# A change to a kernel

A Trainium2 kernel in Tile for eight cores. Each change is traced through the code before it is run; then its result is given, and at the end why.

## The inputs

From the reference program:

~~~python
kernel_name = 'mk_adj_resnorm_d1_adj_r2_eda5fe'
~~~

The reference program's inputs, by name, type and shape, before any split over the cores:

~~~text
x: bfloat16 [64, 128, 512]
adj: bfloat16 [64, 128, 128]
L0_gnn_n2e_q_w: bfloat16 [512, 512]
L0_gnn_n2e_q_b: bfloat16 [512]
L0_gnn_n2e_k_w: bfloat16 [512, 512]
L0_gnn_n2e_k_b: bfloat16 [512]
L0_gnn_n2e_v_w: bfloat16 [512, 512]
L0_gnn_n2e_v_b: bfloat16 [512]
L0_gnn_e2n_q_w: bfloat16 [512, 512]
L0_gnn_e2n_q_b: bfloat16 [512]
L0_gnn_e2n_k_w: bfloat16 [512, 512]
L0_gnn_e2n_k_b: bfloat16 [512]
L0_gnn_e2n_v_w: bfloat16 [512, 512]
L0_gnn_e2n_v_b: bfloat16 [512]
L0_gnn_norm1_g: bfloat16 [512]
L0_gnn_norm1_b: bfloat16 [512]
L0_gnn_norm2_g: bfloat16 [512]
L0_gnn_norm2_b: bfloat16 [512]
L0_gnn_norm3_g: bfloat16 [512]
L0_gnn_norm3_b: bfloat16 [512]
L0_gnn_ffn_w1: bfloat16 [2048, 512]
L0_gnn_ffn_b1: bfloat16 [2048]
L0_gnn_ffn_w2: bfloat16 [512, 2048]
L0_gnn_ffn_b2: bfloat16 [512]
~~~

## The kernel

This version passes the check below.

~~~python
from concourse import mybir
import concourse.bass as bass
import concourse.replica_groups as rg
from concourse.libnrt import PhysicalAddress
from concourse.masks import make_identity
BF = mybir.dt.bfloat16
F32 = mybir.dt.float32
ACT = mybir.ActivationFunctionType
OP = mybir.AluOpType
AX = mybir.AxisListType
ADD_MIN = None
NG = 8
P = 128
D = 512
H = 8
EPS = 1e-5
NEG = -1e30
def input_shard_spec():
    ax = ("core_a", "core_b", "hbm")
    pre = "L0_gnn_"
    spec = {"x": (ax, None, None), "adj": (ax, None, None)}
    for nme in ("e2n_q_w", "e2n_k_w", "e2n_v_w"):
        spec[pre + nme] = (ax[:2], ax[2])
    spec[pre + "ffn_w1"] = (ax, None)
    spec[pre + "ffn_w2"] = (None, ax)
    spec[pre + "ffn_b1"] = (ax,)
    return spec
def kernel(tc, ins, outs):
    nc = tc.nc
    out = outs[0][:]
    W = {k[len("L0_gnn_"):]: v[:] for k, v in ins.items() if k.startswith("L0_gnn_")}
    x, adj = ins["x"][:], ins["adj"][:]
    import contextlib
    es = contextlib.ExitStack()
    with es:
        const = es.enter_context(tc.sbuf_pool(name="const", bufs=1))
        wp = es.enter_context(tc.sbuf_pool(name="wp", bufs=1))
        stg = es.enter_context(tc.sbuf_pool(name="stg", bufs=1))
        act = es.enter_context(tc.sbuf_pool(name="act", bufs=2))
        att = es.enter_context(tc.sbuf_pool(name="att", bufs=2))
        sml = es.enter_context(tc.sbuf_pool(name="sml", bufs=4))
        ps_s = es.enter_context(tc.psum_pool(name="ps_s", bufs=4))
        ps_t = es.enter_context(tc.psum_pool(name="ps_t", bufs=2))
        ps_m = es.enter_context(tc.psum_pool(name="ps_m", bufs=2))
        dram = es.enter_context(tc.tile_pool(name="dram", bufs=1, space=bass.MemoryType.DRAM))
        idb = const.tile([P, P], BF, name="idb")
        make_identity(nc, idb[:])
        warm = const.tile([P, 1], F32, name="warm")
        nc.vector.memset(warm[:], 0.0)
        epst = const.tile([P, 1], F32, name="epst")
        nc.vector.memset(epst[:], EPS)
        mhalf = const.tile([P, 1], F32, name="mhalf")
        nc.gpsimd.memset(mhalf[:], -0.5)
        xn = const.tile([P, NG, D], BF, name="xn")
        xr = x.rearrange("g p f -> p g f")
        stage = act.tile([P, 16, D], BF, name="stage", tag="hT", bufs=1)
        def load_w(ap, eng, k):
            t = stage[:, k * 4:k * 4 + 4, :]
            eng.dma_start(out=t, in_=ap)
            return t
        def wsrc(name):
            return W[name].rearrange("(c p) i -> p c i", p=P)
        rowsA = ["n2e_q_b", "n2e_k_b"]
        rowsB = ["e2n_q_b", "e2n_k_b", "norm1_g", "norm1_b", "norm2_g", "norm2_b", "ffn_b1"]
        NA, NR = 8, 4 * 6 + 2 + 8
        NB = NR - NA
        vrowA = const.tile([NA, P], BF, name="vrowA")
        vrowB = att.tile([P, 4, P], BF, name="vrowB", tag="bb", bufs=1)[0:NB, 0, :]
        col = {}
        def load_rows(names, t, r0, base, eng):
            for nme in names:
                n = W[nme].shape[0] // P
                eng.dma_start(out=t[r0 - base:r0 - base + n, :], in_=W[nme].rearrange("(c p) -> c p", p=P))
                col[nme] = r0
                r0 += n
        bc = {}
        def load_bc(nme):
            t = const.tile([P, D], BF, name="bc_" + nme)
            nc.sync.dma_start(out=t[:], in_=W[nme].unsqueeze(0).to_broadcast([P, D]))
            bc[nme] = t
        wn = {}
        nc.sync.dma_start(out=xn[:, 0:2, :], in_=xr[:, 0:2, :])
        wn["n2e_q_w"] = load_w(wsrc("n2e_q_w"), nc.scalar, 0)
        load_rows(rowsA, vrowA, 0, 0, nc.sync)
        nc.sync.dma_start(out=xn[:, 2:4, :], in_=xr[:, 2:4, :])
        wn["n2e_k_w"] = load_w(wsrc("n2e_k_w"), nc.scalar, 1)
        sE = stg.tile([P, 3, 256], BF, name="sE")
        s1 = stage[:, 12:14, :]
        s2 = stage[:, 14:16, :].rearrange("p a (b f) -> p (a b) f", f=256)
        for k, nme in enumerate(("e2n_k_w", "e2n_v_w", "e2n_q_w")):
            nc.scalar.dma_start(out=sE[:, k, :], in_=W[nme])
        adn = const.tile([P, NG, P], BF, name="adn")
        nc.scalar.dma_start(out=adn[:], in_=adj.rearrange("g p f -> p g f"))
        load_rows(rowsB, vrowB, NA, NA, nc.gpsimd)
        wn["n2e_v_w"] = load_w(wsrc("n2e_v_w"), nc.sync, 2)
        nc.sync.dma_start(out=s1, in_=W["ffn_w1"].rearrange("(c p) i -> p c i", p=P))
        nc.sync.dma_start(out=s2, in_=W["ffn_w2"].rearrange("(c p) f -> p c f", p=P))
        load_bc("n2e_v_b")
        nc.sync.dma_start(out=xn[:, 4:8, :], in_=xr[:, 4:8, :])
        for nme in ["e2n_v_b", "norm2_g", "norm2_b", "ffn_b2", "norm3_g", "norm3_b"]:
            load_bc(nme)
        PE, DVE, SCA, POOL = (mybir.EngineType.PE, mybir.EngineType.DVE, mybir.EngineType.Activation, mybir.EngineType.Pool)
        evi = [0]
        def evac(dst, src):
            evi[0] += 1
            if evi[0] % 3 == 0:
                nc.scalar.activation(dst, src, ACT.Copy)
            else:
                nc.vector.tensor_copy(dst, src)
        vcol = const.tile([P, NR], F32, name="vcol")
        vcolb = const.tile([P, NR], BF, name="vcolb")
        def do_vcol(vrow, r0, n):
            pt = ps_t.tile([P, 8, P], BF, name="tp", tag="tp")
            nc.tensor.transpose(pt[:, 0, 0:n], vrow, idb[0:n, 0:n])
            nc.vector.tensor_copy(vcol[:, r0:r0 + n], pt[:, 0, 0:n])
            nc.vector.tensor_copy(vcolb[:, r0:r0 + n], pt[:, 0, 0:n])
        def vc(nme, c):
            k = col[nme] + c
            return vcol[:, k:k + 1]
        wT = {}
        for nme in ["n2e_q_w", "n2e_k_w", "n2e_v_w"]:
            wT[nme] = wp.tile([P, 4, D], BF, name="T_" + nme)
        WE, WF = 768, 2052
        mineE = wp.tile([P, WE], BF, name="mineE")
        mineF = wp.tile([P, WF], BF, name="mineF")
        allE = wp.tile([P, 8, WE], BF, name="allE")
        allF = wp.tile([P, 8, WF], BF, name="allF")
        def w1_lhs(ic, f):
            return allF[:, f // 2, ic * 256 + (f % 2) * P:ic * 256 + (f % 2) * P + P]
        def w2_rhs(f):
            return allF[:, f // 2, 1024 + (f % 2) * D:1024 + (f % 2) * D + D]
        def k2_lhs(ic, oc):
            return allE[:, 2 * oc + ic // 2, (ic % 2) * 384:(ic % 2) * 384 + P]
        def v2_rhs(ic):
            return allE[:, ic // 2::2, (ic % 2) * 384 + P:(ic % 2) * 384 + 256]
        def q2_lhs(ic, oc):
            return allE[:, 2 * oc + ic // 2, (ic % 2) * 384 + 256:(ic % 2) * 384 + 384]
        def n2e_lhs(nme):
            return lambda ic, oc: wT[nme][:, ic, oc * P:(oc + 1) * P]
        xT = [const.tile([P, 4, D], BF, name=f"xT{h}") for h in range(2)]
        mB = const.tile([P, NG, P], BF, name="mB")
        mBT = const.tile([P, NG, P], BF, name="mBT")
        r3 = const.tile([P, NG, D], BF, name="r3")
        b1c = const.tile([P, 16], F32, name="b1c")
        k2b = const.tile([P, 4], F32, name="k2b")
        v2b = const.tile([P, D], F32, name="v2b")
        cb2 = const.tile([P, D], BF, name="cb2")
        qT = [act.tile([P, 4, D], BF, name="qT", tag="qT") for h in range(2)]
        kT = [act.tile([P, 4, D], BF, name="kT", tag="kT") for h in range(2)]
        q2T = [act.tile([P, 4, D], BF, name="q2T", tag="q2T") for h in range(2)]
        k2T = [act.tile([P, 4, D], BF, name="k2T", tag="k2T") for h in range(2)]
        n1T = [act.tile([P, 4, D], BF, name="n1T", tag="n1T") for h in range(2)]
        n2T = [act.tile([P, 4, D], BF, name="n2T", tag="n2T") for h in range(2)]
        def tw_units(t, dst):
            def one(i2):
                pt = ps_t.tile([P, 2, 4, P], BF, name="tp", tag="tp")
                for k in range(2):
                    for oc in range(4):
                        ic = i2 * 2 + k
                        nc.tensor.transpose(pt[:, k, oc, :], t[:, oc, ic * P:(ic + 1) * P], idb[:])
                evac(dst[:, i2 * 2:i2 * 2 + 2, :], pt[:].rearrange("p k o f -> p k (o f)"))
            return [lambda i2=i2: one(i2) for i2 in range(2)]
        def xT_units(h):
            def one(g):
                pt = ps_t.tile([P, 4, 2, P], BF, name="tp", tag="tp")
                for k in range(2):
                    for c in range(4):
                        nc.tensor.transpose(pt[:, c, k, :], xn[:, h * 4 + g + k, c * P:(c + 1) * P], idb[:])
                evac(xT[h][:, :, g * P:(g + 2) * P], pt[:].rearrange("p c k f -> p c (k f)"))
            return [lambda g=g: one(g) for g in (0, 2)]
        def do_masks():
            nc.vector.tensor_scalar(out=mB[:], in0=adn[:], scalar1=0.0, scalar2=NEG, op0=OP.is_le, op1=OP.mult)
            pt = ps_t.tile([P, NG, P], BF, name="tp", tag="tp")
            for g in range(NG):
                nc.tensor.transpose(pt[:, g, :], mB[:, g, :], idb[:])
            nc.vector.tensor_copy(mBT[:], pt[:])
        def proj_units(dst, wt, src, bias, pr):
            ts = slice(pr * 256, pr * 256 + 256)
            def one(o2):
                pm = ps_m.tile([P, 2, 256], F32, name="mm", tag="mm")
                for k in range(2):
                    for ic in range(4):
                        nc.tensor.matmul(pm[:, k, :], lhsT=wt(ic, o2 * 2 + k), rhs=src[:, ic, ts],
                                         start=(ic == 0), stop=(ic == 3))
                for k in range(2):
                    nc.scalar.activation(dst[:, o2 * 2 + k, ts], pm[:, k, :], ACT.Identity, bias=bias(o2 * 2 + k))
            return [lambda o2=o2: one(o2) for o2 in range(2)]
        def e2n_bias():
            b0 = col["norm1_b"]
            bb = att.tile([P, 4, P], BF, name="bb", tag="bb", bufs=1)
            nc.gpsimd.tensor_copy(out=bb[:], in_=vcolb[:, b0:b0 + 4].unsqueeze(2).to_broadcast([P, 4, P]))
            pm = ps_m.tile([P, D], F32, name="mm", tag="mm")
            for oc in range(4):
                for ic in range(4):
                    nc.tensor.matmul(pm[:, oc:oc + 1], lhsT=k2_lhs(ic, oc), rhs=vcolb[:, b0 + ic:b0 + ic + 1],
                                     start=(ic == 0), stop=(ic == 3))
            kb = col["e2n_k_b"]
            nc.vector.tensor_tensor(out=k2b[:], in0=pm[:, 0:4], in1=vcol[:, kb:kb + 4], op=OP.add)
            pm = ps_m.tile([P, D], F32, name="mm", tag="mm")
            for ic in range(4):
                nc.tensor.matmul(pm[:], lhsT=bb[:, ic, :], rhs=v2_rhs(ic), start=(ic == 0), stop=(ic == 3))
            nc.vector.tensor_tensor(out=v2b[:], in0=pm[:], in1=bc["e2n_v_b"][:], op=OP.add)
        def e2n_gain(ic):
            kv = allE[:, ic // 2::2, (ic % 2) * 384:(ic % 2) * 384 + 256]
            nc.vector.tensor_scalar(out=kv, in0=kv, scalar1=vc("norm1_g", ic), scalar2=None, op0=OP.mult)
        def prep_E():
            pt = ps_t.tile([P, 8, P], BF, name="tp", tag="tp")
            for j in range(2):
                for k in range(3):
                    nc.tensor.transpose(pt[:, 3 * j + k, :], sE[:, k, j * P:(j + 1) * P], idb[:])
            nc.vector.tensor_copy(mineE[:], pt[:, 0:6, :].rearrange("p a b -> p (a b)"))
        def prep_F():
            pt = ps_t.tile([P, 4, 2, P], BF, name="tp", tag="tp")
            for ic in range(4):
                for c in range(2):
                    nc.tensor.transpose(pt[:, ic, c, :], s1[:, c, ic * P:(ic + 1) * P], idb[:])
            raw = att.tile([P, 4, 256], BF, name="raw", tag="w")
            nc.vector.tensor_copy(raw[:], pt[:].rearrange("p a c f -> p a (c f)"))
            pt = ps_t.tile([P, 2, 4, P], BF, name="tp", tag="tp")
            for c in range(2):
                for oc in range(4):
                    nc.tensor.transpose(pt[:, c, oc, :], s2[:, oc, c * P:(c + 1) * P], idb[:])
            nc.scalar.activation(mineF[:, 1024:2048], pt[:].rearrange("p c o f -> p (c o f)"), ACT.Copy)
            b0, kb = col["norm2_b"], col["ffn_b1"]
            pm = ps_m.tile([P, D], F32, name="mm", tag="mm")
            for c in range(2):
                for ic in range(4):
                    nc.tensor.matmul(pm[:, c:c + 1], lhsT=raw[:, ic, c * P:(c + 1) * P],
                                     rhs=vcolb[:, b0 + ic:b0 + ic + 1], start=(ic == 0), stop=(ic == 3))
            b1 = sml.tile([P, 2], F32, name="b1", tag="b1")
            nc.vector.tensor_tensor(out=b1[:], in0=pm[:, 0:2], in1=vcol[:, kb:kb + 2], op=OP.add)
            nc.vector.tensor_copy(mineF[:, 2048:2050], b1[:])
            nc.vector.tensor_tensor(out=mineF[:, 2050:2052], in0=b1[:], in1=mineF[:, 2048:2050], op=OP.subtract)
            for ic in range(4):
                nc.vector.tensor_scalar(out=mineF[:, ic * 256:(ic + 1) * 256], in0=raw[:, ic, :],
                                        scalar1=vc("norm2_g", ic), scalar2=None, op0=OP.mult)
        class Att:
            def __init__(self, kind, g):
                self.kind, self.g = kind, g
                self.hf, self.gi = divmod(g, 4)
                self.ts = slice(self.gi * P, (self.gi + 1) * P)
                if kind == 1:
                    self.q, self.k, self.mask, self.wv, self.src = qT[self.hf], kT[self.hf], mBT, (lambda ic: wT["n2e_v_w"][:, ic, :]), xT[self.hf]
                else:
                    self.q, self.k, self.mask, self.wv, self.src = q2T[self.hf], k2T[self.hf], mB, v2_rhs, n1T[self.hf]
            def scores(self):
                self.sc = [ps_s.tile([P, 4, P], F32, name="sc", tag="sc") for _ in range(2)]
                self.nmx = sml.tile([P, H], F32, name="nmx", tag="nmx")
                self.sm = sml.tile([P, H], F32, name="sm", tag="sm")
                for a in range(2):
                    r = slice(64 * a, 64 * a + 64)
                    for c in range(4):
                        nc.tensor.matmul(self.sc[a][:, c, :], lhsT=self.q[r, c, self.ts], rhs=self.k[r, c, self.ts],
                                         start=True, stop=True)
            def maskmax(self, half):
                for c in (2 * half, 2 * half + 1):
                    for a in range(2):
                        h = 2 * c + a
                        nc.vector.tensor_tensor_reduce(out=self.sc[a][:, c, :], in0=self.sc[a][:, c, :],
                                                       in1=self.mask[:, self.g, :], scale=-0.125, scalar=3e38,
                                                       op0=OP.add, op1=OP.min, accum_out=self.nmx[:, h:h + 1])
            def vproj(self):
                self.v = att.tile([P, D], BF, name="v", tag="v", bufs=3)
                pm = ps_m.tile([P, D], F32, name="mm", tag="mm")
                for ic in range(4):
                    nc.tensor.matmul(pm[:], lhsT=self.src[:, ic, self.ts], rhs=self.wv(ic),
                                     start=(ic == 0), stop=(ic == 3))
                nc.scalar.activation(self.v[:], pm[:], ACT.Copy)
            def exp(self, a):
                if a == 0:
                    self.w = att.tile([P, 2, 4, P], BF, name="w", tag="w")
                for c in range(4):
                    h = 2 * c + a
                    nc.scalar.activation(self.w[:, a, c, :], self.sc[a][:, c, :], ACT.Exp, bias=self.nmx[:, h:h + 1],
                                         scale=-1.0, accum_out=self.sm[:, h:h + 1])
            def wtrans(self):
                self.pt = ps_t.tile([P, 2, 4, P], BF, name="tp", tag="tp")
                for a in range(2):
                    for c in range(4):
                        nc.tensor.transpose(self.pt[:, a, c, :], self.w[:, a, c, :], idb[:])
            def wevac(self):
                self.wt = att.tile([P, 2, 4, P], BF, name="wt", tag="wt")
                nc.vector.tensor_copy(self.wt[:], self.pt[:])
                self.rs = sml.tile([P, H], F32, name="rs", tag="rs")
                nc.vector.reciprocal(self.rs[:], self.sm[:])
            def av(self):
                self.pav = ps_m.tile([P, H, 64], F32, name="av", tag="mm")
                for h in range(H):
                    nc.tensor.matmul(self.pav[:, h, :], lhsT=self.wt[:, h % 2, h // 2, :],
                                     rhs=self.v[:, h * 64:(h + 1) * 64], start=True, stop=True)
            def zmul(self):
                self.z = att.tile([P, D], F32, name="z", tag="z")
                nc.vector.tensor_tensor(out=self.z[:].rearrange("p (h d) -> p h d", h=H), in0=self.pav[:],
                                        in1=self.rs[:].unsqueeze(2).to_broadcast([P, H, 64]), op=OP.mult)
            def xv(self):
                g = self.g
                if self.kind == 1:
                    self.xvt = r3[:, g, :]
                    nc.gpsimd.tensor_tensor(out=self.xvt, in0=xn[:, g, :], in1=bc["n2e_v_b"][:], op=OP.add)
                else:
                    t = att.tile([P, D], BF, name="xv", tag="xb")
                    self.xvt = t[:]
                    nc.gpsimd.tensor_tensor(out=self.xvt, in0=xn[:, g, :], in1=v2b[:], op=OP.add)
            def resid(self):
                nc.gpsimd.tensor_tensor(out=self.z[:], in0=self.z[:], in1=self.xvt, op=OP.add)
            def bn(self):
                self.mv = sml.tile([P, 2], F32, name="mv", tag="mv")
                self.rstd = sml.tile([P, 1], F32, name="rstd", tag="rstd")
                ln_stats(self.z[:], self.mv, self.rstd)
            def apply(self):
                self.n = att.tile([P, D], BF, name="n1", tag="n1")
                nc.vector.tensor_scalar(out=self.n[:], in0=self.z[:], scalar1=self.mv[:, 0:1], scalar2=self.rstd[:],
                                        op0=OP.subtract, op1=OP.mult)
            def to_T(self):
                self.pt2 = ps_t.tile([P, 4, P], BF, name="tp", tag="tp")
                for c in range(4):
                    nc.tensor.transpose(self.pt2[:, c, :], self.n[:, c * P:(c + 1) * P], idb[:])
            def Tevac(self):
                dst = (n1T if self.kind == 1 else n2T)[self.hf]
                nc.vector.tensor_copy(dst[:, :, self.ts], self.pt2[:])
            def mk_r3(self):
                if self.kind == 2:
                    g = self.g
                    nc.gpsimd.tensor_tensor(out=r3[:, g, :], in0=self.n[:], in1=bc["norm2_g"][:], op=OP.mult)
                    nc.gpsimd.tensor_tensor(out=r3[:, g, :], in0=r3[:, g, :], in1=cb2[:], op=OP.add)
        def ln_stats_act(z, mv, rstd):
            st = sml.tile([P, 6], F32, name="st", tag="st")
            nc.vector.bn_stats(st[:], z)
            nc.vector.bn_aggr(mv[:], st[:])
            sd = sml.tile([P, 1], F32, name="sd", tag="sd")
            nc.scalar.activation(sd[:], mv[:, 1:2], ACT.Sqrt, bias=epst[:])
            return sd
        def ln_stats(z, mv, rstd):
            st = sml.tile([P, 6], F32, name="st", tag="st")
            nc.vector.bn_stats(st[:], z)
            nc.vector.bn_aggr(mv[:], st[:])
            nc.gpsimd.tensor_scalar(out=rstd[:], in0=mv[:, 1:2], scalar1=EPS, scalar2=None, op0=OP.add)
            nc.gpsimd.tensor_tensor(out=rstd[:], in0=rstd[:], in1=mhalf[:], op=OP.pow)
        def ln(z, dst):
            mv = sml.tile([P, 2], F32, name="mv", tag="mv")
            rstd = sml.tile([P, 1], F32, name="rstd", tag="rstd")
            ln_stats(z, mv, rstd)
            nc.vector.tensor_scalar(out=dst, in0=z, scalar1=mv[:, 0:1], scalar2=rstd[:], op0=OP.subtract, op1=OP.mult)
        def run(units):
            for u in units:
                u()
        fq = []
        def fill(n):
            for _ in range(n):
                if fq:
                    fq.pop(0)()
        order = [(1, g) for g in range(NG)] + [(2, g) for g in range(NG)]
        jobs = [Att(k, g) for k, g in order]
        def J(i):
            return jobs[i] if 0 <= i < len(jobs) else None
        hTs = [None, None]
        def ffn1_units(hf):
            hTs[hf] = act.tile([P, 16, D], BF, name="hT", tag="hT", bufs=1)
            def one(f):
                pm = ps_m.tile([P, D], F32, name="mm", tag="mm")
                for ic in range(4):
                    nc.tensor.matmul(pm[:], lhsT=w1_lhs(ic, f), rhs=n2T[hf][:, ic, :],
                                     start=(ic == 0), stop=(ic == 3))
                nc.scalar.activation(hTs[hf][:, f, :], pm[:], ACT.Gelu, bias=b1c[:, f:f + 1])
            return [lambda f=f: one(f) for f in range(16)]
        zf = [None] * NG
        def ffn2_units(g, pool, tag, ident):
            hf, gi = divmod(g, 4)
            st = {}
            def piece(q):
                if q == 0:
                    st["pm"] = pool.tile([P, D], F32, name="y", tag=tag)
                    if ident:
                        nc.tensor.matmul(st["pm"][:], lhsT=idb[:], rhs=r3[:, g, :], start=True, stop=False)
                for f in range(q * 4, q * 4 + 4):
                    nc.tensor.matmul(st["pm"][:], lhsT=hTs[hf][:, f, gi * P:(gi + 1) * P], rhs=w2_rhs(f),
                                     start=(f == 0 and not ident), stop=(f == 15))
                if q == 3 and ident:
                    zf[g] = st["pm"]
                elif q == 3:
                    zf[g] = att.tile([P, D], F32, name="zf", tag="zf", bufs=4)
                    nc.vector.tensor_tensor(out=zf[g][:], in0=st["pm"][:], in1=r3[:, g, :], op=OP.add)
            return [lambda q=q: piece(q) for q in range(4)]
        def slot(t, f1=1, f2=1, before_v=()):
            a, b, c, d = J(t), J(t - 1), J(t - 2), J(t - 3)
            if a:
                a.scores()
            if b:
                b.exp(0)
                b.exp(1)
            if a:
                a.maskmax(0)
            if c:
                c.av()
                c.zmul()
                c.xv()
                c.resid()
            if d:
                d.apply()
                d.mk_r3()
            run(before_v)
            if a:
                a.maskmax(1)
                a.vproj()
            fill(f1)
            if c:
                c.bn()
            if d:
                d.to_T()
                d.Tevac()
            if b:
                b.wtrans()
                b.wevac()
            fill(f2)
        def xb(g):
            nc.vector.tensor_tensor(out=xn[:, g, :], in0=xn[:, g, :], in1=bc["norm3_b"][:], op=OP.add)
        class Fin:
            def __init__(self, g):
                self.g = g
            def s1(self):
                g = self.g
                self.mv = sml.tile([P, 2], F32, name="mv", tag="mv")
                self.rstd = sml.tile([P, 1], F32, name="rstd", tag="rstd")
                if g < 4:
                    ln_stats(zf[g][:], self.mv, self.rstd)
                else:
                    self.sd = ln_stats_act(zf[g][:], self.mv, self.rstd)
            def s2(self):
                g = self.g
                n3 = att.tile([P, D], BF, name="n3", tag="n1")
                nc.vector.scalar_tensor_tensor(out=n3[:], in0=zf[g][:], scalar=self.mv[:, 0:1], in1=bc["norm3_g"][:],
                                               op0=OP.subtract, op1=OP.mult)
                if g >= 4:
                    nc.vector.reciprocal(self.rstd[:], self.sd[:])
                self.t = att.tile([P, D], BF, name="t", tag="t")
                nc.vector.scalar_tensor_tensor(out=self.t[:], in0=n3[:], scalar=self.rstd[:], in1=xn[:, g, :],
                                               op0=OP.mult, op1=OP.add)
                self.mv2 = sml.tile([P, 2], F32, name="mv2", tag="mv2")
                self.rstd2 = sml.tile([P, 1], F32, name="rstd2", tag="rstd2")
                if g < 4:
                    ln_stats(self.t[:], self.mv2, self.rstd2)
                else:
                    self.sd2 = ln_stats_act(self.t[:], self.mv2, self.rstd2)
            def s3(self):
                if self.g >= 4:
                    nc.vector.reciprocal(self.rstd2[:], self.sd2[:])
                nc.vector.tensor_scalar(out=r3[:, self.g, :], in0=self.t[:], scalar1=self.mv2[:, 0:1],
                                        scalar2=self.rstd2[:], op0=OP.subtract, op1=OP.mult)
            def s4(self):
                g = self.g
                y = r3[:, g, :]
                for arm in tc.SwitchCoreId([mybir.EngineType.Pool, mybir.EngineType.SP], n=128):
                    lg = arm.logical
                    r = lg % 8
                    base = lg - r
                    root = PhysicalAddress.from_phys(rg.logical_to_physical_core_id(base, arm.node_id_4), node_id=arm.node_id_4)
                    if r == 0:
                        nc.sync.dma_start(out=out[g], in_=y)
                        if g == 0:
                            cc.wait_entry_barrier(synchronizes=[recv[g][:]])
                        tot = 0
                        for k in range(1, 8):
                            ph = rg.logical_to_physical_core_id(base + k, arm.node_id_4)
                            tot += bin(rg.get_dma_mask_from_physical(ph, root.phys)).count("1")
                        cc.wait_inc(cc.sems[g], tot, acquire=[recv[g][:]])
                        dst = out.rearrange("(r g) p f -> r g p f", g=NG)[1:8, g]
                        nc.sync.dma_start(out=dst, in_=recv[g][:])
                    else:
                        cc.remote_dma(recv[g][r - 1], y, remote_sem=cc.sems[g], pid=root.pnc, routing_id=root.rid,
                                      dma_engine_mask=rg.get_dma_mask_from_physical(arm.pa.phys, root.phys))
        recv = [dram.tile([7, P, D], BF, name=f"recv{g}") for g in range(NG)]
        with tc.collective(replica_groups=[list(range(8))], shared_outs=[allE[:], allF[:]] + [r[:] for r in recv],
                           sems=NG + 2) as cc, tc.manual_schedule(engines={PE, DVE, SCA, POOL}):
            def qk(p):
                h, pr = divmod(p, 2)
                return (proj_units(qT[h], n2e_lhs("n2e_q_w"), xT[h], lambda c: vc("n2e_q_b", c), pr)
                        + proj_units(kT[h], n2e_lhs("n2e_k_w"), xT[h], lambda c: vc("n2e_k_b", c), pr))
            def qk2(p):
                h, pr = divmod(p, 2)
                return (proj_units(q2T[h], q2_lhs, xT[h], lambda c: vc("e2n_q_b", c), pr)
                        + proj_units(k2T[h], k2_lhs, n1T[h], lambda c: k2b[:, c:c + 1], pr))
            nc.scalar.activation(warm[:], warm[:], ACT.Exp)
            run(xT_units(0)[:1])
            run(tw_units(wn["n2e_q_w"], wT["n2e_q_w"]))
            do_vcol(vrowA[:], 0, NA)
            run(xT_units(0)[1:])
            run(tw_units(wn["n2e_k_w"], wT["n2e_k_w"]))
            u = qk(0)
            run(u[:2])
            do_masks()
            run(u[2:])
            prep_E()
            inc = cc.remote_dma_broadcast_einops(allE[:], mineE[:], remote_sem=cc.sems[NG], repeat="R p f -> S p R f")
            cc.wait_inc(cc.sems[NG], inc, acquire=[allE[:]])
            run(tw_units(wn["n2e_v_w"], wT["n2e_v_w"]))
            fq += qk(1)
            slot(0, 1, 2)
            do_vcol(vrowB, NA, NB)
            prep_F()
            inc = cc.remote_dma_broadcast_einops(allF[:], mineF[:], remote_sem=cc.sems[NG + 1], repeat="R p f -> S p R f")
            cc.wait_inc(cc.sems[NG + 1], inc, acquire=[allF[:]])
            fq += xT_units(1) + qk(2)
            slot(1, 1, 2)
            nc.gpsimd.tensor_tensor(out=cb2[:], in0=bc["norm2_b"][:], in1=bc["ffn_b2"][:], op=OP.add)
            e2n_bias()
            slot(2, 1, 2)
            e2n_gain(0)
            e2n_gain(1)
            fq += qk(3)
            slot(3, 1, 1)
            e2n_gain(2)
            slot(4)
            e2n_gain(3)
            slot(5, 1, 0)
            for p in range(4):
                fq += qk2(p)
                fill(1)
                slot(6 + 2 * p)
                slot(7 + 2 * p, 1, 0)
            slot(14)
            nc.vector.tensor_tensor(out=b1c[:].rearrange("p (r c) -> p r c", c=2), in0=allF[:, :, 2048:2050],
                                    in1=allF[:, :, 2050:2052], op=OP.add)
            fq += ffn1_units(0)
            fill(99)
            for g in range(4):
                xb(g)
                fq += ffn2_units(g, ps_m, "mm", False)
            fin = [Fin(g) for g in range(NG)]
            slot(15, 1, 2)
            slot(16, 1, 3)
            fin[0].s1()
            slot(17, 1, 3)
            fin[0].s2()
            fin[1].s1()
            slot(18, 5, 0)
            fin[0].s3()
            fin[0].s4()
            fin[1].s2()
            hu = ffn1_units(1)
            run(hu[:3])
            fin[2].s1()
            fin[1].s3()
            fin[1].s4()
            fin[2].s2()
            fin[3].s1()
            run(hu[3:6])
            fin[2].s3()
            fin[2].s4()
            fin[3].s2()
            run(hu[6:9])
            fin[3].s3()
            fin[3].s4()
            for g in range(4, NG):
                xb(g)
            run(hu[9:])
            for g in range(4, NG):
                run(ffn2_units(g, ps_s, "sc", True))
                fin[g].s1()
                fin[g].s2()
                fin[g].s3()
                fin[g].s4()
~~~

## The check

Each version is built for the chip and then run in the instruction-level simulator with its race detector on. The run must end, and the outputs must be finite and agree with the reference within bounds. A version can fail by a data race, a semaphore race, a deadlock, NaN or inf, wrong values, a read of memory that it has not written, or a refusal by the build. The simulator fills memory that was never written with NaN and refuses most reads of bytes that still belong to an earlier tile. Tile gives a tile its slot at its first write; tiles of one tag take their slots in the order in which the code first writes them, while other ready work may be reordered; a deadlock over slots is found when the kernel is built.

## Change 1, to the kernel above

~~~diff
--- before.py
+++ after.py
@@ -41,12 +41,15 @@
         sml = es.enter_context(tc.sbuf_pool(name="sml", bufs=4))
         ps_s = es.enter_context(tc.psum_pool(name="ps_s", bufs=4))
         ps_t = es.enter_context(tc.psum_pool(name="ps_t", bufs=2))
-        ps_m = es.enter_context(tc.psum_pool(name="ps_m", bufs=2))
+        ps_b = es.enter_context(tc.psum_pool(name="ps_b", bufs=1))
+        ps_m = es.enter_context(tc.psum_pool(name="ps_m", bufs=1))
         dram = es.enter_context(tc.tile_pool(name="dram", bufs=1, space=bass.MemoryType.DRAM))
         idb = const.tile([P, P], BF, name="idb")
         make_identity(nc, idb[:])
         warm = const.tile([P, 1], F32, name="warm")
         nc.vector.memset(warm[:], 0.0)
+        wz = const.tile([P, D], BF, name="wz")
+        nc.vector.memset(wz[:], 0.0)
         epst = const.tile([P, 1], F32, name="epst")
         nc.vector.memset(epst[:], EPS)
         mhalf = const.tile([P, 1], F32, name="mhalf")
@@ -54,10 +57,6 @@
         xn = const.tile([P, NG, D], BF, name="xn")
         xr = x.rearrange("g p f -> p g f")
         stage = act.tile([P, 16, D], BF, name="stage", tag="hT", bufs=1)
-        def load_w(ap, eng, k):
-            t = stage[:, k * 4:k * 4 + 4, :]
-            eng.dma_start(out=t, in_=ap)
-            return t
         def wsrc(name):
             return W[name].rearrange("(c p) i -> p c i", p=P)
         rowsA = ["n2e_q_b", "n2e_k_b"]
@@ -78,12 +77,16 @@
             t = const.tile([P, D], BF, name="bc_" + nme)
             nc.sync.dma_start(out=t[:], in_=W[nme].unsqueeze(0).to_broadcast([P, D]))
             bc[nme] = t
-        wn = {}
+        def load_half(nme, k, h, eng):
+            eng.dma_start(out=stage[:, k * 4:k * 4 + 4, h * 256:h * 256 + 256], in_=wsrc(nme)[:, :, h * 256:h * 256 + 256])
+        wn = {nme: stage[:, k * 4:k * 4 + 4, :] for k, nme in enumerate(("n2e_q_w", "n2e_k_w", "n2e_v_w"))}
+        load_half("n2e_q_w", 0, 0, nc.scalar)
         nc.sync.dma_start(out=xn[:, 0:2, :], in_=xr[:, 0:2, :])
-        wn["n2e_q_w"] = load_w(wsrc("n2e_q_w"), nc.scalar, 0)
+        load_half("n2e_q_w", 0, 1, nc.scalar)
+        load_half("n2e_k_w", 1, 0, nc.sync)
         load_rows(rowsA, vrowA, 0, 0, nc.sync)
+        load_half("n2e_k_w", 1, 1, nc.scalar)
         nc.sync.dma_start(out=xn[:, 2:4, :], in_=xr[:, 2:4, :])
-        wn["n2e_k_w"] = load_w(wsrc("n2e_k_w"), nc.scalar, 1)
         sE = stg.tile([P, 3, 256], BF, name="sE")
         s1 = stage[:, 12:14, :]
         s2 = stage[:, 14:16, :].rearrange("p a (b f) -> p (a b) f", f=256)
@@ -92,7 +95,8 @@
         adn = const.tile([P, NG, P], BF, name="adn")
         nc.scalar.dma_start(out=adn[:], in_=adj.rearrange("g p f -> p g f"))
         load_rows(rowsB, vrowB, NA, NA, nc.gpsimd)
-        wn["n2e_v_w"] = load_w(wsrc("n2e_v_w"), nc.sync, 2)
+        load_half("n2e_v_w", 2, 0, nc.sync)
+        load_half("n2e_v_w", 2, 1, nc.sync)
         nc.sync.dma_start(out=s1, in_=W["ffn_w1"].rearrange("(c p) i -> p c i", p=P))
         nc.sync.dma_start(out=s2, in_=W["ffn_w2"].rearrange("(c p) f -> p c f", p=P))
         load_bc("n2e_v_b")
@@ -107,6 +111,11 @@
                 nc.scalar.activation(dst, src, ACT.Copy)
             else:
                 nc.vector.tensor_copy(dst, src)
+        mmb = ps_m.tile([P, 2, 256], F32, name="mmb")
+        mmi = [0]
+        def half_bank():
+            mmi[0] ^= 1
+            return mmb[:, mmi[0], :]
         vcol = const.tile([P, NR], F32, name="vcol")
         vcolb = const.tile([P, NR], BF, name="vcolb")
         def do_vcol(vrow, r0, n):
@@ -176,27 +185,24 @@
             nc.vector.tensor_copy(mBT[:], pt[:])
         def proj_units(dst, wt, src, bias, pr):
             ts = slice(pr * 256, pr * 256 + 256)
-            def one(o2):
-                pm = ps_m.tile([P, 2, 256], F32, name="mm", tag="mm")
-                for k in range(2):
-                    for ic in range(4):
-                        nc.tensor.matmul(pm[:, k, :], lhsT=wt(ic, o2 * 2 + k), rhs=src[:, ic, ts],
-                                         start=(ic == 0), stop=(ic == 3))
-                for k in range(2):
-                    nc.scalar.activation(dst[:, o2 * 2 + k, ts], pm[:, k, :], ACT.Identity, bias=bias(o2 * 2 + k))
-            return [lambda o2=o2: one(o2) for o2 in range(2)]
+            def one(oc):
+                pm = half_bank()
+                for ic in range(4):
+                    nc.tensor.matmul(pm, lhsT=wt(ic, oc), rhs=src[:, ic, ts], start=(ic == 0), stop=(ic == 3))
+                nc.scalar.activation(dst[:, oc, ts], pm, ACT.Identity, bias=bias(oc))
+            return [lambda oc=oc: one(oc) for oc in range(4)]
         def e2n_bias():
             b0 = col["norm1_b"]
             bb = att.tile([P, 4, P], BF, name="bb", tag="bb", bufs=1)
             nc.gpsimd.tensor_copy(out=bb[:], in_=vcolb[:, b0:b0 + 4].unsqueeze(2).to_broadcast([P, 4, P]))
-            pm = ps_m.tile([P, D], F32, name="mm", tag="mm")
+            pm = half_bank()
             for oc in range(4):
                 for ic in range(4):
                     nc.tensor.matmul(pm[:, oc:oc + 1], lhsT=k2_lhs(ic, oc), rhs=vcolb[:, b0 + ic:b0 + ic + 1],
                                      start=(ic == 0), stop=(ic == 3))
             kb = col["e2n_k_b"]
             nc.vector.tensor_tensor(out=k2b[:], in0=pm[:, 0:4], in1=vcol[:, kb:kb + 4], op=OP.add)
-            pm = ps_m.tile([P, D], F32, name="mm", tag="mm")
+            pm = ps_b.tile([P, D], F32, name="bg", tag="bg")
             for ic in range(4):
                 nc.tensor.matmul(pm[:], lhsT=bb[:, ic, :], rhs=v2_rhs(ic), start=(ic == 0), stop=(ic == 3))
             nc.vector.tensor_tensor(out=v2b[:], in0=pm[:], in1=bc["e2n_v_b"][:], op=OP.add)
@@ -222,7 +228,7 @@
                     nc.tensor.transpose(pt[:, c, oc, :], s2[:, oc, c * P:(c + 1) * P], idb[:])
             nc.scalar.activation(mineF[:, 1024:2048], pt[:].rearrange("p c o f -> p (c o f)"), ACT.Copy)
             b0, kb = col["norm2_b"], col["ffn_b1"]
-            pm = ps_m.tile([P, D], F32, name="mm", tag="mm")
+            pm = half_bank()
             for c in range(2):
                 for ic in range(4):
                     nc.tensor.matmul(pm[:, c:c + 1], lhsT=raw[:, ic, c * P:(c + 1) * P],
@@ -261,7 +267,7 @@
                                                        op0=OP.add, op1=OP.min, accum_out=self.nmx[:, h:h + 1])
             def vproj(self):
                 self.v = att.tile([P, D], BF, name="v", tag="v", bufs=3)
-                pm = ps_m.tile([P, D], F32, name="mm", tag="mm")
+                pm = ps_b.tile([P, D], F32, name="bg", tag="bg")
                 for ic in range(4):
                     nc.tensor.matmul(pm[:], lhsT=self.src[:, ic, self.ts], rhs=self.wv(ic),
                                      start=(ic == 0), stop=(ic == 3))
@@ -284,7 +290,7 @@
                 self.rs = sml.tile([P, H], F32, name="rs", tag="rs")
                 nc.vector.reciprocal(self.rs[:], self.sm[:])
             def av(self):
-                self.pav = ps_m.tile([P, H, 64], F32, name="av", tag="mm")
+                self.pav = ps_b.tile([P, H, 64], F32, name="av", tag="bg")
                 for h in range(H):
                     nc.tensor.matmul(self.pav[:, h, :], lhsT=self.wt[:, h % 2, h // 2, :],
                                      rhs=self.v[:, h * 64:(h + 1) * 64], start=True, stop=True)
@@ -357,7 +363,7 @@
         def ffn1_units(hf):
             hTs[hf] = act.tile([P, 16, D], BF, name="hT", tag="hT", bufs=1)
             def one(f):
-                pm = ps_m.tile([P, D], F32, name="mm", tag="mm")
+                pm = ps_s.tile([P, D], F32, name="mf", tag="sc")
                 for ic in range(4):
                     nc.tensor.matmul(pm[:], lhsT=w1_lhs(ic, f), rhs=n2T[hf][:, ic, :],
                                      start=(ic == 0), stop=(ic == 3))
@@ -381,13 +387,12 @@
                     zf[g] = att.tile([P, D], F32, name="zf", tag="zf", bufs=4)
                     nc.vector.tensor_tensor(out=zf[g][:], in0=st["pm"][:], in1=r3[:, g, :], op=OP.add)
             return [lambda q=q: piece(q) for q in range(4)]
-        def slot(t, f1=1, f2=1, before_v=()):
+        def slot(t, f1=2, f2=2, before_v=(), f3=0):
             a, b, c, d = J(t), J(t - 1), J(t - 2), J(t - 3)
             if a:
                 a.scores()
             if b:
                 b.exp(0)
-                b.exp(1)
             if a:
                 a.maskmax(0)
             if c:
@@ -398,11 +403,14 @@
             if d:
                 d.apply()
                 d.mk_r3()
+            fill(f1)
             run(before_v)
+            if b:
+                b.exp(1)
             if a:
                 a.maskmax(1)
                 a.vproj()
-            fill(f1)
+            fill(f2)
             if c:
                 c.bn()
             if d:
@@ -411,7 +419,7 @@
             if b:
                 b.wtrans()
                 b.wevac()
-            fill(f2)
+            fill(f3)
         def xb(g):
             nc.vector.tensor_tensor(out=xn[:, g, :], in0=xn[:, g, :], in1=bc["norm3_b"][:], op=OP.add)
         class Fin:
@@ -480,43 +488,49 @@
                 return (proj_units(q2T[h], q2_lhs, xT[h], lambda c: vc("e2n_q_b", c), pr)
                         + proj_units(k2T[h], k2_lhs, n1T[h], lambda c: k2b[:, c:c + 1], pr))
             nc.scalar.activation(warm[:], warm[:], ACT.Exp)
+            pw = ps_s.tile([P, D], F32, name="pw", tag="sc")
+            for _ in range(6):
+                nc.tensor.matmul(pw[:], lhsT=wz[:, 0:P], rhs=wz[:], start=True, stop=True)
+            tq, tk = tw_units(wn["n2e_q_w"], wT["n2e_q_w"]), tw_units(wn["n2e_k_w"], wT["n2e_k_w"])
+            run(tq[:1])
             run(xT_units(0)[:1])
-            run(tw_units(wn["n2e_q_w"], wT["n2e_q_w"]))
+            run(tq[1:])
+            run(tk[:1])
             do_vcol(vrowA[:], 0, NA)
+            u = qk(0)
+            run(u[:4])
+            run(tk[1:])
             run(xT_units(0)[1:])
-            run(tw_units(wn["n2e_k_w"], wT["n2e_k_w"]))
-            u = qk(0)
-            run(u[:2])
+            run(u[4:6])
             do_masks()
-            run(u[2:])
+            run(u[6:])
             prep_E()
             inc = cc.remote_dma_broadcast_einops(allE[:], mineE[:], remote_sem=cc.sems[NG], repeat="R p f -> S p R f")
             cc.wait_inc(cc.sems[NG], inc, acquire=[allE[:]])
-            run(tw_units(wn["n2e_v_w"], wT["n2e_v_w"]))
             fq += qk(1)
-            slot(0, 1, 2)
+            slot(0, 2, 2, tw_units(wn["n2e_v_w"], wT["n2e_v_w"]))
             do_vcol(vrowB, NA, NB)
             prep_F()
             inc = cc.remote_dma_broadcast_einops(allF[:], mineF[:], remote_sem=cc.sems[NG + 1], repeat="R p f -> S p R f")
             cc.wait_inc(cc.sems[NG + 1], inc, acquire=[allF[:]])
             fq += xT_units(1) + qk(2)
-            slot(1, 1, 2)
+            slot(1, 4, 2)
             nc.gpsimd.tensor_tensor(out=cb2[:], in0=bc["norm2_b"][:], in1=bc["ffn_b2"][:], op=OP.add)
             e2n_bias()
-            slot(2, 1, 2)
+            slot(2, 2, 3)
             e2n_gain(0)
             e2n_gain(1)
             fq += qk(3)
-            slot(3, 1, 1)
+            slot(3, 2, 3)
             e2n_gain(2)
             slot(4)
             e2n_gain(3)
-            slot(5, 1, 0)
+            slot(5, 99, 0)
             for p in range(4):
                 fq += qk2(p)
                 fill(1)
                 slot(6 + 2 * p)
-                slot(7 + 2 * p, 1, 0)
+                slot(7 + 2 * p, 99, 0)
             slot(14)
             nc.vector.tensor_tensor(out=b1c[:].rearrange("p (r c) -> p r c", c=2), in0=allF[:, :, 2048:2050],
                                     in1=allF[:, :, 2050:2052], op=OP.add)
@@ -524,15 +538,16 @@
             fill(99)
             for g in range(4):
                 xb(g)
-                fq += ffn2_units(g, ps_m, "mm", False)
+                fq += ffn2_units(g, ps_s, "sc", False)
             fin = [Fin(g) for g in range(NG)]
-            slot(15, 1, 2)
-            slot(16, 1, 3)
+            slot(15, 0, 2)
+            slot(16, 2, 2)
             fin[0].s1()
-            slot(17, 1, 3)
+            slot(17, 2, 2)
             fin[0].s2()
             fin[1].s1()
-            slot(18, 5, 0)
+            slot(18, 4, 0, (), 1)
+            fill(99)
             fin[0].s3()
             fin[0].s4()
             fin[1].s2()
~~~

### Trace

1. The diff in order.
 - Pools: `ps_m` goes from 2 banks to 1; `ps_b` with 1 bank is new.
 - `wz`, bf16 [128,512], is new in `const` and zeroed by VectorE.
 - `load_w` is replaced by `load_half`, giving two column halves per n2e weight into `stage`.
 - `mmb` is one persistent PSUM tile [P,2,256] F32; `half_bank()` alternates its halves.
 - `proj_units` gives 4 one-`oc` units instead of 2. The small sums in `e2n_bias` and `prep_F` use `half_bank()`.
 - `vproj`, `av` and the `v2b` sum use tag "bg" (1 buffer).
 - `ffn1_units` and the first-half `ffn2_units` use `ps_s` tag "sc".
 - `slot` moves `fill(f1)`, `fill(f2)` and `exp(1)`, and adds `f3`.
 - The startup order, the `pw` warm-up matmuls and the fill counts of the `slot` calls change.

2. Space. PSUM: 4 + 2 + 1 + 1 = 8 banks, exactly the eight per partition that the Trainium skill's PSUM page gives. `mmb` takes 2·256·4 = 2048 bytes, one bank. SBUF: const before the change about 41.8 KB, wp 63,048 bytes, sE 1,536, act 65,536, att 30,720, sml about 1.3 KB; near 204 KB in all. `wz` adds 1,024. The limit is about 208 KiB, so about 7 KB remain. It fits.

3. Weight loads. `load_half(nme, k, h)` writes `stage[:, k*4:k*4+4, h*256:h*256+256]` from the same columns of `wsrc(nme)`, [128,4,256] on both sides. `tw_units` unit i2 reads columns (2·i2+k)·128, that is 0–255 for i2=0 and 256–511 for i2=1: exactly half h=i2. Both halves of q, k and v are issued, k=0,1,2. All bytes read have a writer, and the read-after-write edges come from the tile.

4. Shared bank: does a start in one half of `mmb` destroy the other half's sum? The PSUM page says that the first matmul's flag clears the written bits of the whole 2 KiB bank, not its data. Two groups open at once would break. In `one(oc)`, `for ic in range(4)` runs the group to `stop` before the next `half_bank()`, and PE is in `manual_schedule`, so groups run one after another: oc=0 half 1, oc=1 half 0, oc=3 half 0. In `e2n_bias` each column `oc` finishes its four ic before the next. `prep_F` has the same form with c=0,1. A finished half keeps its data. No partial sum is exposed.

5. Bank collision: PE writes half 0 while ScalarE reads half 1 of the same bank? That would be an error if unordered. Both halves are views of one tile, `mmb[:, mmi[0], :]`, and Tile's bank-level dependency tracking serializes two engines on one bank within a tensor. Reuse of a half after two units waits for its reader by the same history. The cost is time only.

6. Startup. `xT_units(0)[:1]` writes xT[0] columns 0–255; `tq` both units; `do_vcol(vrowA...)` writes vcol columns 0–7. `u[:4]` are the four q units with pr=0 and read columns 0–255: written. `tk[1:]` precedes `u[4:6]`, the k units. `xT_units(0)[1:]` writes columns 256–511 before any `qk(1)`. `u[6:]` completes kT. `pw` reads only `wz`, which is memset; nobody reads `pw`, so its slot is free after six matmuls.

7. Fill counts, first trips. `qk(p)` now holds 8 units.
 - After `fq += qk(1)`, slot 0 pops 2+2, leaving 4. Its `before_v` transposes n2e_v ahead of `a.vproj()`.
 - Then 2 xT units and 8 of `qk(2)`: 14. Slot 1 pops 4 (the end of `qk(1)`) and 2 (both xT units), leaving 8. Slot 2's scores need `qk(1)`: done.
 - Slot 2 pops 5, leaving 3; `qk(3)` makes 11; slot 3 pops 5, leaving 6 of `qk(3)`. Slot 4's scores need `qk(2)` and xT[1]: done.
 - Slot 4 pops 4, leaving 2; slot 5 pops the rest. Slot 6 needs `qk(3)`: done.

8. Middle trips. `qk2(p)`: `fill(1)`, slot 6+2p pops 4, slot 7+2p with 99 pops the last 3. Jobs 8+2p and 9+2p score from slot 8+2p onward: ready. The units read n1T of groups 2p and 2p+1, evacuated in slots 2p+3 and 2p+4, before slot 6+2p. The last `e2n_gain(3)` comes before slot 5, and `e2n_bias` comes before every gain. No stale read.

9. "sc" slots: can the later `exp(1)` or the FFN tiles starve `scores`? Slot t writes two tiles while job t−1 holds two. Both exps of t−1 are issued within slot t, so slot t+1 finds two free. `exp(1)` depends on `maskmax` of slot t−1 only, and the fills placed before it in slots 0–14 use `mmb` or `tp`, not "sc".
 - After slot 14, job 14 holds two; sixteen `mf` tiles rotate through the other two, each freed by its Gelu.
 - Slot 15 writes job 15's two. With f1=0 no `y` is written before `exp(1)` of 14; y0 follows in f2.
 - Slot 16's f1=2 finishes y0, which already has its slot; then `exp(1)` of 15; then y1. No cycle.

10. "bg" with one buffer. In slot t, `c.av()` writes, `c.zmul()` reads on VectorE, then `a.vproj()` writes and ScalarE copies. `zmul` follows `maskmax(0)`, which waits only on scores already issued on PE. The ScalarE copy follows `exp(1)`, whose inputs are older. The next `av` waits for that copy. `e2n_bias` takes the bank between slots 1 and 2 after job 1's copy. Every wait points backwards.

11. Last trips. `fq` holds 16 pieces after four `ffn2_units`. Slot 15 pops 2, slot 16 pops 4 (total 6), so `zf[0]` exists before `fin[0].s1()`. Slot 17 reaches 10, so `zf[1]` exists before `fin[1].s1()`. Slot 18 pops 4+0+1 (15), and `fill(99)` pops the last before `ffn1_units(1)` rewrites hT. `zf[2]` and `zf[3]` exist for their `s1`. r3 for groups 0–3 was made in slots 11–14. The ident `y` tiles for g=4..7 need at most four slots with no scores alive.

12. Weighing. The collective lines and semaphores are unaltered, and their inputs `mineE` and `mineF` are still prepared before the sends. The riskiest new access is the two halves of `mmb` sharing one bank; serial groups on PE and bank-level ordering within the one tile close it. No fault was found, so the forecast is a pass.

Verdict before the run: it passes the check (chance of passing: 88 in 100).

### Result

The version passed the check.

## Why change 1 passed

A near version was refused by the build:

~~~text
ValueError: Not enough space for pool "ps_m" with 4 kb per partition, max_allocated=0 in MemoryType.PSUM. There was 1 banks left
Pool allocated at kernel.py:51
~~~

From that version to this one:

~~~diff
--- before.py
+++ after.py
@@ -43,5 +43,5 @@
         ps_t = es.enter_context(tc.psum_pool(name="ps_t", bufs=2))
         ps_b = es.enter_context(tc.psum_pool(name="ps_b", bufs=1))
-        ps_m = es.enter_context(tc.psum_pool(name="ps_m", bufs=2))
+        ps_m = es.enter_context(tc.psum_pool(name="ps_m", bufs=1))
         dram = es.enter_context(tc.tile_pool(name="dram", bufs=1, space=bass.MemoryType.DRAM))
         idb = const.tile([P, P], BF, name="idb")
@@ -112,4 +112,9 @@
             else:
                 nc.vector.tensor_copy(dst, src)
+        mmb = ps_m.tile([P, 2, 256], F32, name="mmb")
+        mmi = [0]
+        def half_bank():
+            mmi[0] ^= 1
+            return mmb[:, mmi[0], :]
         vcol = const.tile([P, NR], F32, name="vcol")
         vcolb = const.tile([P, NR], BF, name="vcolb")
@@ -182,8 +187,8 @@
             ts = slice(pr * 256, pr * 256 + 256)
             def one(oc):
-                pm = ps_m.tile([P, 256], F32, name="mm", tag="mm")
+                pm = half_bank()
                 for ic in range(4):
-                    nc.tensor.matmul(pm[:], lhsT=wt(ic, oc), rhs=src[:, ic, ts], start=(ic == 0), stop=(ic == 3))
-                nc.scalar.activation(dst[:, oc, ts], pm[:], ACT.Identity, bias=bias(oc))
+                    nc.tensor.matmul(pm, lhsT=wt(ic, oc), rhs=src[:, ic, ts], start=(ic == 0), stop=(ic == 3))
+                nc.scalar.activation(dst[:, oc, ts], pm, ACT.Identity, bias=bias(oc))
             return [lambda oc=oc: one(oc) for oc in range(4)]
         def e2n_bias():
@@ -191,5 +196,5 @@
             bb = att.tile([P, 4, P], BF, name="bb", tag="bb", bufs=1)
             nc.gpsimd.tensor_copy(out=bb[:], in_=vcolb[:, b0:b0 + 4].unsqueeze(2).to_broadcast([P, 4, P]))
-            pm = ps_m.tile([P, 256], F32, name="mm", tag="mm")
+            pm = half_bank()
             for oc in range(4):
                 for ic in range(4):
@@ -224,5 +229,5 @@
             nc.scalar.activation(mineF[:, 1024:2048], pt[:].rearrange("p c o f -> p (c o f)"), ACT.Copy)
             b0, kb = col["norm2_b"], col["ffn_b1"]
-            pm = ps_m.tile([P, 256], F32, name="mm", tag="mm")
+            pm = half_bank()
             for c in range(2):
                 for ic in range(4):
~~~

The easiest place to break was PSUM space. The Trainium skill's PSUM page gives 8 banks of 2 KiB per partition. Before `ps_m`, the pools `ps_s` (4), `ps_t` (2) and `ps_b` (1) take 7. The line `ps_m = es.enter_context(tc.psum_pool(name="ps_m", bufs=1))` takes the eighth.

The near version had `bufs=2` there, with tiles `ps_m.tile([P, 256], F32, name="mm", tag="mm")`. Such a tile needs 1 KiB, but PSUM tiles are padded to a bank, so two buffers asked for the "4 kb per partition" of the message with "1 banks left". That rule is pinned by the message.

The fix puts both halves in one tile, `mmb = ps_m.tile([P, 2, 256], F32, name="mmb")`, 2048 bytes, so two accumulation targets now share a bank. By the PSUM page a `start` clears the written bits of the whole bank but not its data. `one(oc)` runs `for ic in range(4)` to its `stop` before another `half_bank()` user begins, with PE in the manual schedule, so no partial sum is open when the other half starts. ScalarE reading one half while TensorE writes the other would collide on the chip; Tile's bank-level tracking within one tensor serializes them.

The trace in hindsight. The forecast was right. Step 2 counted the 8 banks, and steps 4 and 5 closed the shared bank; these decided it.

Step 2's SBUF parts recount right. For wp, the three `wT` tiles take 12,288, `mineE` 1,536, `mineF` 4,104, `allE` 12,288 and `allF` 32,832, which gives 63,048. For act, `hT` is 16,384 and six tags at two 4,096-byte buffers are 49,152: 65,536. Only the remainder in step 2 is wrong: about 212,800 less about 204,000 and less 1,024 leaves near 8 KB, not "about 7 KB". The conclusion that it fits stands.

The fill counts in steps 7, 8 and 11 recount the same. The result settles the space and slot-cycle doubts for the build; bank collision on a chip is not run.

To carry over. When a PSUM pool is split, count whole banks per buffer, since a half-bank tile still takes one. If two accumulation targets then share a bank, check that each group reaches its stop before the other starts and that both are views of one tile.
